# First full version of a gated cross-attention block with a top-2 mixture of experts, in raw Bass with hand-placed semaphores on all five engines

A Trainium2 kernel in raw Bass, reviewed for correctness before it was run.

## The reference

~~~python
import numpy as np
import jax
import jax.numpy as jnp
def _softmax(x, axis=-1):
    return jax.nn.softmax(x, axis=axis)
def _gelu(x):
    return jax.nn.gelu(x, approximate=True)
def _silu(x):
    return jax.nn.silu(x)
def _sigmoid(x):
    return jax.nn.sigmoid(x)
def _layernorm(x, axis=-1, eps=1e-05):
    m = jnp.mean(x, axis=axis, keepdims=True)
    v = jnp.var(x, axis=axis, keepdims=True)
    return (x - m) / jnp.sqrt(v + eps)
def _scatter_add(tgt, idx, src, axis=0):
    return tgt.at[idx].add(src)
def _segment_sum(src, seg, n):
    return jax.ops.segment_sum(src, seg, n)
kernel_name = 'mk_flamingo_gated_d1_seqx_r8_65a035'
def setup_inputs(seed: int=0):
    np.random.seed(seed)
    _w = jnp.asarray
    def _rec_inputs():
        import jax
        import jax.numpy as jnp
        _rk = jax.random.key(seed)
        x = -0.0002928 + 1 * jax.random.normal(jax.random.fold_in(_rk, 1), (4, 512, 128), jnp.float32)
        _lenS = 512 - jax.random.randint(jax.random.fold_in(_rk, 7), (4,), 0, max(1, 512 // 4) + 1, jnp.int32)
        _lenS2 = 77 - jax.random.randint(jax.random.fold_in(_rk, 8), (4,), 0, max(1, 77 // 4) + 1, jnp.int32)
        _ctx_1024P = jax.random.normal(jax.random.fold_in(_rk, 11), (4, 16, 128), jnp.float32)
        _ctx_1024c = jax.random.dirichlet(jax.random.fold_in(_rk, 511), 0.3 * jnp.ones((16,), jnp.float32), (4, 77))
        _ctx_1024t = jnp.einsum('bsk,bkd->bsd', _ctx_1024c, _ctx_1024P)
        _ctx_1024t = _ctx_1024t * jax.lax.rsqrt(jnp.mean(jnp.square(_ctx_1024t)) + 1e-12) * 0.953939
        ctx_1024 = 4.13588e-05 + 0.999923 * (_ctx_1024t + 0.3 * jax.random.normal(jax.random.fold_in(_rk, 611), (4, 77, 128), jnp.float32))
        _g = jax.random.normal(jax.random.fold_in(_rk, 9001), (2, 1), jnp.float32)
        _g = jnp.sign(_g) * jnp.maximum(jnp.abs(_g), 1.0) + (_g == 0) * 1.0
        g_xattn = _g[0]
        g_ffn = _g[1]
        return (x, ctx_1024, g_xattn, g_ffn)
    x, ctx_1024, g_xattn, g_ffn = _rec_inputs()
    def _L0_xattn_setup():
        import jax, jax.numpy as jnp
        import numpy as np
        HIDDEN = 128
        NUM_HEADS = 16
        HEAD_DIM = HIDDEN // NUM_HEADS
        key = jax.random.key(seed)
        k1, k2, k3, k4, k5, k6 = jax.random.split(key, 6)
        B, SQ, SKV = (4, 128, 256)
        s = HIDDEN ** (-0.5)
        return {'xq': jax.random.normal(k1, (B, SQ, HIDDEN), jnp.float32), 'xkv': jax.random.normal(k2, (B, SKV, HIDDEN), jnp.float32), 'Wq': jax.random.normal(k3, (HIDDEN, HIDDEN), jnp.float32) * s, 'Wkv': jax.random.normal(k4, (2 * HIDDEN, HIDDEN), jnp.float32) * s, 'Wout': jax.random.normal(k5, (HIDDEN, HIDDEN), jnp.float32) * s, 'bout': jax.random.normal(k6, (HIDDEN,), jnp.float32) * 0.01}
    _L0_xattn_all = _L0_xattn_setup()
    _L0_xattn_in = {k: v for k, v in _L0_xattn_all.items() if k in ('Wq', 'Wkv', 'Wout', 'bout')}
    del _L0_xattn_all
    def _L0_ffn_setup():
        import jax, jax.numpy as jnp
        import numpy as np
        D_MODEL, D_FF, N_EXPERTS, TOP_K = (128, 512, 8, 2)
        key = jax.random.key(seed)
        k0, k1, k2, k3 = jax.random.split(key, 4)
        x = jax.random.normal(k0, (2, 256, D_MODEL), dtype=jnp.float32)
        Wg = jax.random.normal(k1, (D_MODEL, N_EXPERTS), dtype=jnp.float32) * 0.02
        W1 = jax.random.normal(k2, (N_EXPERTS, D_MODEL, D_FF), dtype=jnp.float32) * 0.02
        b1 = jnp.zeros((N_EXPERTS, D_FF), dtype=jnp.float32)
        W2 = jax.random.normal(k3, (N_EXPERTS, D_FF, D_MODEL), dtype=jnp.float32) * 0.02
        b2 = jnp.zeros((N_EXPERTS, D_MODEL), dtype=jnp.float32)
        return {'x': x, 'Wg': Wg, 'W1': W1, 'b1': b1, 'W2': W2, 'b2': b2}
    _L0_ffn_all = _L0_ffn_setup()
    _L0_ffn_in = {k: v for k, v in _L0_ffn_all.items() if k in ('Wg', 'W1', 'b1', 'W2', 'b2')}
    del _L0_ffn_all
    return {'x': x, 'ctx_1024': ctx_1024, 'g_xattn': g_xattn, 'g_ffn': g_ffn, 'L0_xattn_Wq': _L0_xattn_in['Wq'], 'L0_xattn_Wkv': _L0_xattn_in['Wkv'], 'L0_xattn_Wout': _L0_xattn_in['Wout'], 'L0_xattn_bout': _L0_xattn_in['bout'], 'L0_ffn_Wg': _L0_ffn_in['Wg'], 'L0_ffn_W1': _L0_ffn_in['W1'], 'L0_ffn_b1': _L0_ffn_in['b1'], 'L0_ffn_W2': _L0_ffn_in['W2'], 'L0_ffn_b2': _L0_ffn_in['b2']}
def reference(x, ctx_1024, g_xattn, g_ffn, L0_xattn_Wq, L0_xattn_Wkv, L0_xattn_Wout, L0_xattn_bout, L0_ffn_Wg, L0_ffn_W1, L0_ffn_b1, L0_ffn_W2, L0_ffn_b2):
    import jax
    import jax.numpy as jnp
    def _L0_xattn_ref(xq, xkv, Wq, Wkv, Wout, bout):
        import jax, jax.numpy as jnp
        import numpy as np
        HIDDEN = 128
        NUM_HEADS = 16
        HEAD_DIM = HIDDEN // NUM_HEADS
        B, SQ, H = xq.shape
        SKV = xkv.shape[1]
        scale = HEAD_DIM ** (-0.5)
        q = (xq @ Wq.T).reshape(B, SQ, NUM_HEADS, HEAD_DIM)
        kv = (xkv @ Wkv.T).reshape(B, SKV, 2, NUM_HEADS, HEAD_DIM)
        k, v = (kv[:, :, 0], kv[:, :, 1])
        att = jax.nn.softmax(jnp.einsum('bxhd,byhd->bhxy', q, k) * scale, axis=-1)
        x = jnp.einsum('bhxy,byhd->bxhd', att, v).reshape(B, SQ, H)
        return x @ Wout.T + bout
    def _L0_ffn_ref(x, Wg, W1, b1, W2, b2):
        import jax, jax.numpy as jnp
        import numpy as np
        D_MODEL, D_FF, N_EXPERTS, TOP_K = (128, 512, 8, 2)
        B = x.shape[:-1]
        xs = x.reshape(-1, x.shape[-1])
        T = xs.shape[0]
        gate_logits = xs @ Wg
        weights, sel = jax.lax.top_k(gate_logits, TOP_K)
        weights = jax.nn.softmax(weights.astype(jnp.float32), axis=1).astype(x.dtype)
        h = jax.nn.relu(jnp.einsum('td,edf->etf', xs, W1) + b1[:, None, :])
        out_e = jnp.einsum('etf,efd->etd', h, W2) + b2[:, None, :]
        tok = jnp.arange(T)
        picked = out_e[sel, tok[:, None]]
        out = jnp.einsum('tk,tkd->td', weights, picked)
        return out.reshape(*B, x.shape[-1])
    x = x + jnp.tanh(g_xattn[0]) * _L0_xattn_ref(_layernorm(x, axis=-1), ctx_1024, L0_xattn_Wq, L0_xattn_Wkv, L0_xattn_Wout, L0_xattn_bout)
    x = x + jnp.tanh(g_ffn[0]) * _L0_ffn_ref(_layernorm(x, axis=-1), L0_ffn_Wg, L0_ffn_W1, L0_ffn_b1, L0_ffn_W2, L0_ffn_b2)
    return x
_drawn_inputs = setup_inputs
def setup_inputs(seed=0):
    import zlib
    import numpy as np
    out = dict(_drawn_inputs(seed))
    spreads = {'L0_ffn_b1': (0.0, 0.435), 'L0_ffn_b2': (0.0, 0.1)}
    factors = {'L0_xattn_bout': 5.188}
    for name, (base, spread) in spreads.items():
        noise = np.random.default_rng([zlib.crc32(name.encode()), seed]).standard_normal(out[name].shape)
        drawn = base * np.exp(spread * noise) if base else spread * noise
        out[name] = jnp.asarray(drawn.astype(out[name].dtype))
    for name, factor in factors.items():
        out[name] = (out[name] * factor).astype(out[name].dtype)
    return out
~~~

## The kernel

A first version; none has passed the check yet.

The kernel computes layernorm, 16-head cross-attention and the gated residual for 16 token tiles as a software pipeline across the engines. Projection and routing steps of the neighbouring batches are slotted in between attention tiles. Each token row is then scattered in DRAM to its two experts' regions, and 39 tiles of 128 rows run through the experts with register-indexed weights in a three-slot ring. Results are scattered back per token and choice, weighted by the softmax of the two logits and the tanh gate, and added to the residual.

~~~python
from contextlib import ExitStack
import numpy as np
import concourse.bass as bass
from concourse import mybir
P = 128
B, S, D = 4, 512, 128
KEYS, HEADS, HD = 77, 16, 8
T = S // P
TILES = B * T
GRP = 4
UNITS = HEADS // (2 * GRP)
HK = HEADS * KEYS
CH = -(-HK // P)
CROWS = [min(P, HK - P * c) for c in range(CH)]
H0 = [P * c // KEYS for c in range(CH)]
CHEADS = 3
VW = HD + 1
NMIN = 64
PTG = [range(0, 4), range(4, 8), range(8, CH)]
E, F, KF = 8, 512, 4
TOK = B * S
REG = TOK + P
PADROW = E * REG
ROWW = D + 1
NOWHERE = 1 << 20
NT = (2 * TOK + E * (P - 1)) // P
U = 3
_names = [("ident", P), ("upper", P), ("ones", P), ("kmask", HEADS), ("vmask", CH * CHEADS), ("ebase", E),
          ("desc", E), ("le", E * E), ("tile", NT * E), ("tile128", NT)]
CC, _o = {}, 0
for _n, _w in _names:
    CC[_n] = (_o, _o + _w)
    _o += _w
CW = _o
def constants():
    c = np.zeros((P, CW), np.float32)
    put = lambda n, a: c.__setitem__((slice(None), slice(*CC[n])), np.asarray(a, np.float32).reshape(-1, CC[n][1] - CC[n][0]))
    p = np.arange(P)
    put("ident", np.eye(P))
    put("upper", p[:, None] < p[None, :])
    put("ones", np.ones((P, P)))
    put("kmask", p[:, None] // HD == np.arange(HEADS))
    head = (P * np.arange(CH)[None, :, None] + p[:, None, None]) // KEYS
    want = np.array(H0)[None, :, None] + np.arange(CHEADS)
    put("vmask", (head == want) & (head < HEADS))
    put("ebase", np.tile(REG * np.arange(E), (P, 1)))
    put("desc", np.tile(E - np.arange(E), (P, 1)))
    put("le", np.tile((np.arange(E)[None, :] <= np.arange(E)[:, None]).reshape(-1), (P, 1)))
    put("tile", np.tile(np.repeat(np.arange(NT), E), (P, 1)))
    put("tile128", np.tile(P * np.arange(NT), (P, 1)))
    ids = 2 * (P * np.arange(TILES)[None, :, None] + p[:, None, None]) + np.arange(2)
    i = np.concatenate([ids.reshape(P, -1), np.zeros((P, D)), np.full((P, 1), NOWHERE)], 1)
    return c, i.astype(np.int32)
def flamingo(nc, x, ctx, g_x, g_f, wq, wkv, wout, bout, wg, w1, b1, w2, b2, cf, ci, out):
    f32, bf16, i32 = mybir.dt.float32, mybir.dt.bfloat16, mybir.dt.int32
    ALU, ACT, AX = mybir.AluOpType, mybir.ActivationFunctionType, mybir.AxisListType.X
    ds = bass.ds
    st = ExitStack()
    with st:
        sb = lambda n, s, d=f32: st.enter_context(nc.sbuf_tensor(n, s, d))
        pb = lambda n, s, d=f32: st.enter_context(nc.psum_tensor(n, s, d))
        sem = lambda n: st.enter_context(nc.semaphore(n))
        rows_dram = nc.dram_tensor("rows_by_expert", [PADROW + P, ROWW], f32, kind="Internal").ap()
        y_dram = nc.dram_tensor("expert_results", [2 * TOK, D], f32, kind="Internal").ap()
        cst = sb("cst", [P, CW])
        cint = sb("cint", [P, 2 * TILES + ROWW], i32)
        C = lambda n: cst[:, CC[n][0]:CC[n][1]]
        ident = C("ident")
        w_in = sb("w_in", [P, 4, D])
        wT = sb("wT", [P, 3 * D])
        wvT = sb("wvT", [P, D + NMIN])
        wg_sb = sb("wg_sb", [P, NMIN])
        gates = sb("gates", [P, 2])
        tg = sb("tg", [P, 2])
        bo = sb("bo", [P, D])
        tbo = sb("tbo", [P, D])
        w1_sb = sb("w1_sb", [P, E * F])
        w2_sb = sb("w2_sb", [P, KF, E * D])
        b1_bc = sb("b1_bc", [P, E * F])
        b2_bc = sb("b2_bc", [P, E * D])
        x_sb = sb("x_sb", [P, TILES, D])
        xb = sb("xb", [P, TILES, D])
        x1 = sb("x1", [P, TILES, D])
        ctx_sb = sb("ctx_sb", [KEYS, B, D])
        ctxT = sb("ctxT", [P, 3 * KEYS])
        kT = sb("kT", [P, KEYS])
        kblk = sb("kblk", [P, B, HK])
        vblk = sb("vblk", [P, B, CH, NMIN])
        stat1, mv1, rs1 = sb("stat1", [P, T, 6]), sb("mv1", [P, T, 2]), sb("rs1", [P, T])
        stat2, mv2, rs2 = sb("stat2", [P, T, 6]), sb("mv2", [P, T, 2]), sb("rs2", [P, T])
        root = sb("root", [P, 3, T])
        xn = sb("xn", [P, T, D])
        xnT = sb("xnT", [P, S])
        qT = sb("qT", [P, S])
        smax = sb("smax", [P, 2, HEADS])
        dif = sb("dif", [P, 2, HK])
        prob = sb("prob", [P, 2, HK])
        pT = sb("pT", [P, 2, CH * P])
        rsum = sb("rsum", [P, HEADS])
        attn = sb("attn", [P, T, D])
        attnT = sb("attnT", [P, S])
        xs = sb("xs", [P, T, D])
        xsT = sb("xsT", [P, S])
        lg = sb("lg", [P, T, E])
        top = sb("top", [P, 2, T])
        eq = sb("eq", [P, T, E])
        pick = sb("pick", [P, T])
        oh = sb("oh", [P, 2, T, E])
        ohb = sb("ohb", [P, T, E], bf16)
        ohsum = sb("ohsum", [P, T, E])
        carry = sb("carry", [P, E])
        carryb = sb("carryb", [P, E], bf16)
        csum = sb("csum", [P, E])
        upper_b, ones_b = sb("upper_b", [P, P], bf16), sb("ones_b", [P, P], bf16)
        pos = sb("pos", [P, T, E])
        posk = sb("posk", [P, 2, T, E])
        slotf = sb("slotf", [P, 2 * T])
        slot = sb("slot", [P, 2 * T], i32)
        rows = sb("rows", [P, 2, T, ROWW])
        gap = sb("gap", [P, TILES])
        wts = sb("wts", [P, 4, TILES])
        tb = sb("tb", [P, 4, E])
        tbi = sb("tbi", [P, 3, E], i32)
        cmp = sb("cmp", [P, 3, NT * E])
        tj = sb("tj", [P, 4, NT])
        tab = sb("tab", [P, 2, NT], i32)
        xg = sb("xg", [P, U, ROWW])
        xgT = sb("xgT", [P, U, P])
        h1 = sb("h1", [P, U, F])
        hT = sb("hT", [P, U, F])
        yt = sb("yt", [P, U, D])
        dest = sb("dest", [P, U], i32)
        yy = kblk[:].rearrange("p b n -> p (b n)")[:, 0:TILES * 2 * D].rearrange("p (b t d) -> p b t d", b=B, t=T)
        acc, res = xb, x_sb
        sc_ps = pb("sc_ps", [P, 4, 512])
        pt_ps = pb("pt_ps", [P, 2, 512])
        o_ps = pb("o_ps", [P, 512])
        m_ps = pb("m_ps", [P, 512])
        up_ps, ht_ps = sc_ps[:, 0, :], sc_ps[:, 1, :]
        xt_ps, y_ps = pt_ps[:, 0, 0:P], pt_ps[:, 1, 0:D]
        ld_c, ld_w, ld_g, ld_wg, ld_e = (sem(n) for n in ("ld_c", "ld_w", "ld_g", "ld_wg", "ld_e"))
        ld_x = [sem(f"ld_x{b}") for b in range(B)]
        ld_ctx = sem("ld_ctx")
        set_p = sem("set_p")
        tanh_done = sem("tanh_done")
        d = sem("d")
        xn_done = sem("xn_done")
        xs_done = sem("xs_done")
        id_done = sem("id_done")
        m_full = sem("m_full")
        m_read = sem("m_read")
        k_done = sem("k_done")
        xb_done = sem("xb_done")
        sc_full = sem("sc_full")
        sc_read = sem("sc_read")
        pr_done = sem("pr_done")
        pt_full = sem("pt_full")
        pt_read = sem("pt_read")
        pv_done = sem("pv_done")
        o_read = sem("o_read")
        cast_done = sem("cast_done")
        rank_full = sem("rank_full")
        rank_read = sem("rank_read")
        slots_done = sem("slots_done")
        rows_done = sem("rows_done")
        p_step = sem("p_step")
        scat = sem("scat")
        cnt_full = sem("cnt_full")
        tab_done = sem("tab_done")
        padded = sem("padded")
        x_tile = [sem(f"x_tile{u}") for u in range(U)]
        y_out = [sem(f"y_out{u}") for u in range(U)]
        xt_full, xt_read = sem("xt_full"), sem("xt_read")
        up_full, h_done = sem("up_full"), sem("h_done")
        ht_full, ht_read = sem("ht_full"), sem("ht_read")
        dn_full, y_done = sem("dn_full"), sem("y_done")
        exp_w = sem("exp_w")
        wts_done = sem("wts_done")
        ld_y = [sem(f"ld_y{b}") for b in range(B)]
        res_done = sem("res_done")
        stored = sem("stored")
        block = st.enter_context(nc.Block())
        def tile(i, c):
            return i * U + c, c % U, i + c // U
        PREP = ["ctx", "k", "v", "xn", "q"]
        POST = ["attn", "out", "xs", "logit", "rank"]
        def early(n):
            b, t = divmod(n, T)
            return [("q", b + 1)] if t == T - 1 and b + 1 < B else []
        def late(n):
            b, t = divmod(n, T)
            before = [("ctx",), ("k",), ("v", "xn"), ()][t] if b + 1 < B else ()
            after = [("attn",), ("out",), ("xs",), ("logit", "rank")][t] if b else ()
            return [(s, b + 1) for s in before] + [(s, b - 1) for s in after]
        order = [("w", 0)] + [(s, 0) for s in PREP]
        for n in range(TILES):
            order += early(n) + late(n)
        order += [(s, B - 1) for s in POST]
        M = {s: i + 1 for i, s in enumerate(s for s in order if s[0] != "rank")}
        @block.sync
        def _(sp):
            sp.dma_start(x_sb[:, 0:T, :], x[0].rearrange("(t p) d -> p t d", p=P)).then_inc(ld_x[0], 16)
            sp.dma_start(cst[:], cf).then_inc(ld_c, 16)
            sp.dma_start(ctx_sb[:], ctx.rearrange("b k d -> k b d")).then_inc(ld_ctx, 16)
            sp.dma_start(wg_sb[:, 0:E], wg).then_inc(ld_wg, 16)
            for b in range(1, B):
                sp.dma_start(x_sb[:, T * b:T * b + T, :], x[b].rearrange("(t p) d -> p t d", p=P)).then_inc(ld_x[b], 16)
            sp.dma_start(w1_sb[:].rearrange("p (e f) -> p e f", e=E), w1.rearrange("e d f -> d e f")).then_inc(ld_e, 16)
            for k in range(KF):
                sp.dma_start(w2_sb[:, k, :].rearrange("p (e d) -> p e d", e=E),
                             w2[:, k * P:k * P + P, :].rearrange("e f d -> f e d")).then_inc(ld_e, 16)
            sp.dma_start(b1_bc[:], b1.rearrange("e f -> (e f)").rearrange("(o n) -> o n", o=1).to_broadcast([P, E * F])).then_inc(ld_e, 16)
            sp.dma_start(b2_bc[:], b2.rearrange("e f -> (e f)").rearrange("(o n) -> o n", o=1).to_broadcast([P, E * D])).then_inc(ld_e, 16)
            pad = cint[:, 2 * TILES:].bitcast(f32)
            sp.wait_ge(ld_c, 32)
            sp.dma_start(rows_dram[PADROW:PADROW + P, :], pad).then_inc(padded, 16)
            sp.wait_ge(tab_done, 1)
            for e in range(E):
                tail = sp.value_load(tbi[0:1, 2, e:e + 1], min_val=REG * e, max_val=REG * e + TOK)
                sp.dma_start(rows_dram[ds(tail, P), :], pad).then_inc(padded, 16)
            sp.wait_ge(padded, 16 * (E + 1))
            sp.wait_ge(scat, 16 * 2 * TILES)
            def load(i, c, first):
                j, u, _ = tile(i, c)
                if not first:
                    sp.wait_ge(xt_full, j - U + 1)
                    sp.wait_ge(id_done, j - U + 1)
                row = sp.value_load(tab[0:1, 1, ds(j, 1)], min_val=0, max_val=PADROW)
                sp.dma_start(xg[:, u, :], rows_dram[ds(row, P), :]).then_inc(x_tile[u], 16)
            for u in range(U):
                load(0, u, True)
            with sp.Fori(0, NT // U - 1) as i:
                for c in range(U, 2 * U):
                    load(i, c, False)
            for u in range(U):
                sp.wait_ge(y_out[u], 16 * (NT // U))
            for b in range(B):
                sp.dma_start(yy[:, b, :, :], y_dram[2 * S * b:2 * S * (b + 1), :]
                             .rearrange("(t p k) d -> p t (k d)", p=P, k=2)).then_inc(ld_y[b], 16)
            for b in range(B):
                sp.wait_ge(res_done, b + 1)
                sp.dma_start(out[b].rearrange("(t p) d -> p t d", p=P), res[:, T * b:T * b + T, :]).then_inc(stored, 16)
            sp.wait_ge(stored, 16 * B)
        @block.tensor
        def _(pe):
            def use(step):
                if M[step] > 1:
                    pe.wait_ge(m_read, M[step] - 1)
            def misc(name, b):
                if name == "rank":
                    pe.wait_ge(cast_done, b + 1)
                    if b:
                        pe.wait_ge(rank_read, b)
                    r = o_ps[:, 256:256 + T * E]
                    pe.matmul(r, upper_b[:], ohb[:].rearrange("p t e -> p (t e)"), start=True, stop=False, skip_group_check=True)
                    for k in range(1, T):
                        pe.matmul(r[:, k * E:], ones_b[:], ohb[:, 0:T - k, :].rearrange("p t e -> p (t e)"),
                                  start=False, stop=False, skip_group_check=True)
                    for k in range(T):
                        mm = pe.matmul(r[:, k * E:k * E + E], ones_b[:], carryb[:], start=False, stop=k == T - 1, skip_group_check=True)
                    mm.then_inc(rank_full, 1)
                    return
                use((name, b))
                if name == "ctx":
                    if b == 0:
                        pe.wait_ge(ld_ctx, 16)
                    mm = pe.transpose(m_ps[:, 0:KEYS], ctx_sb[:, b, :], ident[0:KEYS, 0:KEYS])
                elif name == "k":
                    mm = pe.matmul(m_ps[:, 0:KEYS], wT[:, D:2 * D], ctxT[:, 0:KEYS], start=True, stop=True)
                elif name == "v":
                    if b == 0:
                        pe.wait_ge(set_p, 3)
                    for c in range(CH):
                        o = P * c % KEYS
                        mm = pe.matmul(m_ps[0:P, c * CHEADS * HD:c * CHEADS * HD + NMIN], ctxT[:, o:o + P],
                                       wvT[:, H0[c] * HD:H0[c] * HD + NMIN], start=True, stop=True, skip_group_check=True)
                elif name in ("xn", "attn", "xs"):
                    if name == "attn":
                        pe.wait_ge(o_read, T * (b + 1))
                    else:
                        pe.wait_ge(xn_done if name == "xn" else xs_done, b + 1)
                    src = {"xn": xn, "attn": attn, "xs": xs}[name]
                    for t in range(T):
                        mm = pe.transpose(m_ps[:, t * P:t * P + P], src[:, t, :], ident)
                elif name == "q":
                    mm = pe.matmul(m_ps[:], wT[:, 0:D], xnT[:], start=True, stop=True)
                elif name == "out":
                    for t in range(T):
                        mm = pe.matmul(m_ps[:, t * P:t * P + P], attnT[:, t * P:t * P + P], wT[:, 2 * D:], start=True, stop=True, skip_group_check=True)
                elif name == "logit":
                    if b == 0:
                        pe.wait_ge(ld_wg, 16)
                    for t in range(T):
                        mm = pe.matmul(m_ps[:, t * NMIN:t * NMIN + NMIN], xsT[:, t * P:t * P + P], wg_sb[:], start=True, stop=True, skip_group_check=True)
                mm.then_inc(m_full, 1)
            def scores(n):
                b, t = divmod(n, T)
                pe.wait_ge(m_read, M["q", b])
                pe.wait_ge(k_done, b + 1)
                for u in range(UNITS):
                    i = n * UNITS + u
                    if i >= 2:
                        pe.wait_ge(sc_read, i - 1)
                    for g in range(2):
                        h = (2 * u + g) * GRP * KEYS
                        mm = pe.matmul(sc_ps[:, 2 * (i % 2) + g, 0:GRP * KEYS], qT[:, t * P:t * P + P],
                                       kblk[:, b, h:h + GRP * KEYS], start=True, stop=True)
                    mm.then_inc(sc_full, 1)
            def values(n):
                b, t = divmod(n, T)
                pe.wait_ge(pr_done, n + 1)
                for g, cs in enumerate(PTG):
                    i = n * len(PTG) + g
                    if i >= 2:
                        pe.wait_ge(pt_read, i - 1)
                    for k, c in enumerate(cs):
                        mm = pe.transpose(pt_ps[0:CROWS[c], i % 2, k * P:k * P + P], prob[:, n % 2, c * P:c * P + CROWS[c]], ident)
                    mm.then_inc(pt_full, 1)
                if n >= 1:
                    pe.wait_ge(o_read, n)
                if t == 0:
                    pe.wait_ge(m_read, M["v", b])
                for g, cs in enumerate(PTG):
                    pe.wait_ge(pt_read, n * len(PTG) + g + 1)
                    for c in cs:
                        mm = pe.matmul(o_ps[:, H0[c] * VW:H0[c] * VW + NMIN], pT[0:CROWS[c], n % 2, c * P:c * P + P],
                                       vblk[0:CROWS[c], b, c, :],
                                       start=c == 0, stop=c == CH - 1, skip_group_check=True)
                mm.then_inc(pv_done, 1)
            pe.wait_ge(ld_c, 32)
            pe.wait_ge(ld_w, 48)
            for k in range(4):
                mm = pe.transpose(m_ps[:, k * D:k * D + D], w_in[:, k, :], ident)
            mm.then_inc(m_full, 1)
            for name in PREP:
                misc(name, 0)
            scores(0)
            for n in range(TILES):
                for step in early(n):
                    misc(*step)
                if n + 1 < TILES:
                    scores(n + 1)
                for step in late(n):
                    misc(*step)
                values(n)
            for name in POST:
                misc(name, B - 1)
            pe.wait_ge(rank_read, B)
            pe.wait_ge(cast_done, B + 1)
            pe.matmul(o_ps[:, 256:256 + E], ones_b[:], carryb[:], start=True, stop=True).then_inc(cnt_full, 1)
            def x_turn(i, c):
                j, u, w = tile(i, c)
                pe.wait_ge(x_tile[u], 16 * (w + 1))
                if c:
                    pe.wait_ge(xt_read, j)
                pe.transpose(xt_ps, xg[:, u, 0:D], ident).then_inc(xt_full, 1)
            def up(i, c):
                j, u, w = tile(i, c)
                ex = pe.value_load(tab[0:1, 0, ds(j, 1)], min_val=0, max_val=E - 1)
                pe.wait_ge(xt_read, j + 1)
                if c:
                    pe.wait_ge(h_done, j)
                pe.matmul(up_ps, xgT[:, u, :], w1_sb[:, ds(ex * F, F)], start=True, stop=True).then_inc(up_full, 1)
            def h_turn(i, c):
                j, u, w = tile(i, c)
                pe.wait_ge(h_done, j + 1)
                for k in range(KF):
                    mm = pe.transpose(ht_ps[:, k * P:k * P + P], h1[:, u, k * P:k * P + P], ident)
                mm.then_inc(ht_full, 1)
            def down(i, c):
                j, u, w = tile(i, c)
                ex = pe.value_load(tab[0:1, 0, ds(j, 1)], min_val=0, max_val=E - 1)
                pe.wait_ge(ht_read, j + 1)
                if c:
                    pe.wait_ge(y_done, j)
                for k in range(KF):
                    mm = pe.matmul(y_ps, hT[:, u, k * P:k * P + P], w2_sb[:, k, ds(ex * D, D)], start=k == 0, stop=k == KF - 1)
                mm.then_inc(dn_full, 1)
            def step(i, c, turn=True):
                h_turn(i, c - 1)
                if turn:
                    x_turn(i, c + 1)
                up(i, c)
                down(i, c - 1)
            pe.wait_ge(tab_done, 1)
            pe.wait_ge(ld_e, 16 * (3 + KF))
            x_turn(0, 0)
            x_turn(0, 1)
            up(0, 0)
            step(0, 1)
            with pe.Fori(0, NT // U - 1) as i:
                for c in range(2, 2 + U):
                    step(i, c)
            step(NT // U - 1, 2, turn=False)
            h_turn(NT // U - 1, 2)
            down(NT // U - 1, 2)
        @block.scalar
        def _(act):
            act.dma_start(w_in[:, 0, :], wq).then_inc(ld_w, 16)
            act.dma_start(w_in[:, 1:3, :], wkv.rearrange("(k o) i -> o k i", k=2)).then_inc(ld_w, 16)
            act.dma_start(w_in[:, 3, :], wout).then_inc(ld_w, 16)
            act.dma_start(cint[:], ci).then_inc(ld_c, 16)
            act.dma_start(gates[:, 0:1], g_x.rearrange("(o n) -> o n", o=1).to_broadcast([P, 1])).then_inc(ld_g, 16)
            act.dma_start(gates[:, 1:2], g_f.rearrange("(o n) -> o n", o=1).to_broadcast([P, 1])).then_inc(ld_g, 16)
            act.dma_start(bo[:], bout.rearrange("(o n) -> o n", o=1).to_broadcast([P, D])).then_inc(ld_g, 16)
            act.wait_ge(ld_g, 48)
            act.activation(tg[:], gates[:], ACT.Tanh).then_inc(tanh_done, 1)
            def misc(name, b):
                if name in ("ctx", "out", "v", "logit", "rank"):
                    return
                act.wait_ge(m_full, M[name, b])
                if name == "k":
                    if b:
                        act.wait_ge(k_done, b)
                    act.activation(kT[:], m_ps[:, 0:KEYS], ACT.Copy).then_inc(m_read, 1)
                elif name == "q":
                    if b:
                        act.wait_ge(sc_full, UNITS * T * b)
                    act.activation(qT[:], m_ps[:], ACT.Copy).then_inc(m_read, 1)
                else:
                    dst = {"xn": xnT, "attn": attnT, "xs": xsT}[name]
                    act.activation(dst[:], m_ps[:], ACT.Copy).then_inc(m_read, 1)
            def exps(n):
                act.wait_ge(sc_read, UNITS * (n + 1))
                if n >= 2:
                    act.wait_ge(pt_full, len(PTG) * (n - 1))
                act.activation(prob[:, n % 2, :], dif[:, n % 2, :], ACT.Exp).then_inc(pr_done, 1)
            def evac(n):
                if n >= 2:
                    act.wait_ge(pv_done, n - 1)
                for g, cs in enumerate(PTG):
                    i = n * len(PTG) + g
                    act.wait_ge(pt_full, i + 1)
                    full = [c for c in cs if CROWS[c] == P]
                    w = len(full) * P
                    o = cs[0] * P
                    a = act.activation(pT[:, n % 2, o:o + w], pt_ps[:, i % 2, 0:w], ACT.Copy)
                    if len(full) < len(cs):
                        r = CROWS[-1]
                        a = act.activation(pT[0:r, n % 2, o + w:o + w + P], pt_ps[0:r, i % 2, w:w + P], ACT.Copy)
                    a.then_inc(pt_read, 1)
            for name in PREP:
                misc(name, 0)
            exps(0)
            for n in range(TILES):
                for step in early(n):
                    misc(*step)
                if n + 1 < TILES:
                    exps(n + 1)
                for step in late(n):
                    misc(*step)
                evac(n)
            for name in POST:
                misc(name, B - 1)
            act.wait_ge(slots_done, B)
            act.activation(wts[:, 0, :], gap[:], ACT.Exp).then_inc(exp_w, 1)
            def x_copy(i, c):
                j, u, w = tile(i, c)
                act.wait_ge(xt_full, j + 1)
                if c >= U:
                    act.wait_ge(up_full, j - U + 1)
                act.activation(xgT[:, u, :], xt_ps, ACT.Copy).then_inc(xt_read, 1)
            def relu(i, c):
                j, u, w = tile(i, c)
                act.wait_ge(ht_full, j + 1)
                if c >= U:
                    act.wait_ge(dn_full, j - U + 1)
                act.activation(hT[:, u, :], ht_ps, ACT.Relu).then_inc(ht_read, 1)
            def step(i, c):
                relu(i, c - 1)
                x_copy(i, c + 1)
            x_copy(0, 0)
            x_copy(0, 1)
            for c in range(1, U + 1):
                step(0, c)
            with act.Fori(0, NT // U - 2) as i:
                for c in range(U + 1, 2 * U + 1):
                    step(i, c)
            step(NT // U - 2, U + 1)
            relu(NT // U - 2, U + 1)
            relu(NT // U - 2, U + 2)
        @block.vector
        def _(dve):
            n_d = [0]
            def do(ins):
                n_d[0] += 1
                ins.then_inc(d, 1)
                dve.wait_ge(d, n_d[0])
            def read_m(ins):
                ins.then_inc(m_read, 1)
            def inverse_root(y, var):
                v, h, a = root[:, 0, :], root[:, 1, :], root[:, 2, :]
                do(dve.tensor_scalar(v, var, 1e-5, None, ALU.add))
                dve.tensor_scalar(h, v, -0.5, None, ALU.mult)
                do(dve.tensor_single_scalar(a.bitcast(i32), v.bitcast(i32), 1, ALU.logical_shift_right))
                do(dve.tensor_scalar(y.bitcast(i32), a.bitcast(i32), -1.0, float(0x5F3759DF), ALU.mult, ALU.add))
                for _ in range(3):
                    do(dve.tensor_tensor(a, y, y, ALU.mult))
                    do(dve.tensor_tensor(a, a, h, ALU.mult))
                    do(dve.scalar_tensor_tensor(y, a, 1.5, y, ALU.add, ALU.mult))
            def layernorm(src, stat, mv, rs, dst, signal):
                for t in range(T):
                    last = dve.bn_stats(stat[:, t, :], src[:, t, :])
                do(last)
                for t in range(T):
                    last = dve.bn_aggr(mv[:, t, :], stat[:, t, :])
                do(last)
                inverse_root(rs[:], mv[:, :, 1])
                for t in range(T):
                    last = dve.tensor_scalar(dst[:, t, :], src[:, t, :], mv[:, t, 0:1], rs[:, t:t + 1], ALU.subtract, ALU.mult)
                last.then_inc(signal, 1)
            def ln1(b):
                dve.wait_ge(ld_x[b], 16)
                if b:
                    dve.wait_ge(m_full, M["xn", b - 1])
                layernorm(x_sb[:, T * b:T * b + T, :], stat1, mv1, rs1, xn, xn_done)
            def misc(name, b):
                if name == "ctx":
                    dve.wait_ge(m_full, M[name, b])
                    for k in range(3):
                        last = dve.tensor_copy(ctxT[:, k * KEYS:k * KEYS + KEYS], m_ps[:, 0:KEYS])
                    read_m(last)
                    ln1(b)
                elif name == "v":
                    dve.wait_ge(m_full, M[name, b])
                    v = vblk[:, b, :, 0:CHEADS * VW].rearrange("p c (h w) -> p c h w", w=VW)
                    read_m(dve.tensor_tensor(v[:, :, :, 0:HD], m_ps[:, 0:CH * CHEADS * HD].rearrange("p (c h w) -> p c h w", h=CHEADS, w=HD),
                                             C("vmask").rearrange("p (c h) -> p c h", c=CH).unsqueeze(3).to_broadcast([P, CH, CHEADS, HD]), ALU.mult))
                elif name == "out":
                    dve.wait_ge(m_full, M[name, b])
                    dve.wait_ge(xb_done, b + 1)
                    dve.tensor_tensor(x1[:, T * b:T * b + T, :].rearrange("p t d -> p (t d)"), m_ps[:],
                                      xb[:, T * b:T * b + T, :].rearrange("p t d -> p (t d)"), ALU.add).then_inc(m_read, 1)
                    dve.wait_ge(m_read, M[name, b])
                    if b:
                        dve.wait_ge(m_full, M["xs", b - 1])
                        dve.wait_ge(rows_done, b)
                    layernorm(x1[:, T * b:T * b + T, :], stat2, mv2, rs2, xs, xs_done)
                elif name == "logit":
                    dve.wait_ge(m_full, M[name, b])
                    lgp = m_ps[:, 0:T * NMIN].rearrange("p (t n) -> p t n", n=NMIN)[:, :, 0:E]
                    dve.tensor_copy(lg[:], lgp).then_inc(m_read, 1)
                    dve.wait_ge(m_read, M[name, b])
                    bc = lambda a: a.unsqueeze(2).to_broadcast([P, T, E])
                    desc = C("desc").unsqueeze(1).to_broadcast([P, T, E])
                    for k in range(2):
                        do(dve.tensor_reduce(top[:, k, :], lg[:], AX, ALU.max))
                        do(dve.tensor_tensor(eq[:], lg[:], bc(top[:, k, :]), ALU.is_equal))
                        do(dve.tensor_tensor(eq[:], eq[:], desc, ALU.mult))
                        do(dve.tensor_reduce(pick[:], eq[:], AX, ALU.max))
                        do(dve.tensor_tensor(oh[:, k, :, :], desc, bc(pick[:]), ALU.is_equal))
                        if k == 0:
                            do(dve.scalar_tensor_tensor(lg[:], oh[:, 0, :, :], -3e38, lg[:], ALU.mult, ALU.add))
                    dve.tensor_tensor(gap[:, T * b:T * b + T], top[:, 1, :], top[:, 0, :], ALU.subtract)
                    if b:
                        dve.wait_ge(rank_full, b)
                    dve.tensor_copy(carryb[:], carry[:])
                    do(dve.tensor_tensor(ohsum[:], oh[:, 0, :, :], oh[:, 1, :, :], ALU.add))
                    dve.tensor_copy(ohb[:], ohsum[:]).then_inc(cast_done, 1)
                    do(dve.tensor_reduce(csum[:], ohsum[:].rearrange("p t e -> p e t"), AX, ALU.add))
                    do(dve.tensor_tensor(carry[:], carry[:], csum[:], ALU.add))
                elif name == "rank":
                    dve.wait_ge(rank_full, b + 1)
                    dve.tensor_tensor(pos[:], o_ps[:, 256:256 + T * E].rearrange("p (t e) -> p t e", e=E),
                                      C("ebase").unsqueeze(1).to_broadcast([P, T, E]), ALU.add).then_inc(rank_read, 1)
                    dve.wait_ge(rank_read, b + 1)
                    for k in range(2):
                        last = dve.tensor_tensor(posk[:, k, :, :], oh[:, k, :, :], pos[:], ALU.mult)
                    do(last)
                    do(dve.tensor_reduce(slotf[:], posk[:].rearrange("p k t e -> p (k t) e"), AX, ALU.add))
                    if b:
                        dve.wait_ge(scat, 16 * 2 * T * b)
                    dve.tensor_copy(slot[:], slotf[:]).then_inc(slots_done, 1)
            def softmax(n):
                for u in range(UNITS):
                    i = n * UNITS + u
                    dve.wait_ge(sc_full, i + 1)
                    s = sc_ps[:, 2 * (i % 2):2 * (i % 2) + 2, 0:GRP * KEYS].rearrange("p g (h k) -> p g h k", k=KEYS)
                    m = smax[:, u, 0:2 * GRP].rearrange("p (g h) -> p g h", g=2)
                    do(dve.tensor_reduce(m, s, AX, ALU.max))
                    if u == 0 and n >= 2:
                        dve.wait_ge(pr_done, n - 1)
                    o = dif[:, n % 2, u * 2 * GRP * KEYS:(u + 1) * 2 * GRP * KEYS].rearrange("p (g h k) -> p g h k", g=2, k=KEYS)
                    dve.tensor_tensor(o, s, m.unsqueeze(3).to_broadcast([P, 2, GRP, KEYS]), ALU.subtract).then_inc(sc_read, 1)
            def normalise(n):
                b, t = divmod(n, T)
                dve.wait_ge(pv_done, n + 1)
                if t == 0 and b:
                    dve.wait_ge(m_full, M["attn", b - 1])
                ov = o_ps[:, 0:HEADS * VW].rearrange("p (h w) -> p h w", w=VW)
                do(dve.reciprocal(rsum[:], ov[:, :, HD]))
                dve.tensor_tensor(attn[:, t, :].rearrange("p (h w) -> p h w", w=HD), ov[:, :, 0:HD],
                                  rsum[:].unsqueeze(2).to_broadcast([P, HEADS, HD]), ALU.mult).then_inc(o_read, 1)
            do(dve.memset(carry[:], 0.0))
            ln1(0)
            dve.wait_ge(ld_c, 32)
            dve.tensor_copy(upper_b[:], C("upper"))
            do(dve.tensor_copy(ones_b[:], C("ones")))
            dve.wait_ge(set_p, 3)
            for b in range(B):
                last = dve.tensor_copy(vblk[:, b, :, 0:CHEADS * VW].rearrange("p c (h w) -> p c h w", w=VW)[:, :, :, HD],
                                       C("vmask").rearrange("p (c h) -> p c h", c=CH))
            do(last)
            dve.wait_ge(tanh_done, 1)
            dve.wait_ge(m_full, 1)
            dve.tensor_scalar(wT[:, 0:D], m_ps[:, 0:D], float(HD) ** -0.5, None, ALU.mult)
            dve.tensor_copy(wT[:, D:2 * D], m_ps[:, D:2 * D])
            dve.tensor_copy(wvT[:, 0:D], m_ps[:, 2 * D:3 * D])
            read_m(dve.tensor_scalar(wT[:, 2 * D:], m_ps[:, 3 * D:], tg[:, 0:1], None, ALU.mult))
            dve.wait_ge(m_full, M["ctx", 0])
            for k in range(3):
                last = dve.tensor_copy(ctxT[:, k * KEYS:k * KEYS + KEYS], m_ps[:, 0:KEYS])
            read_m(last)
            misc("v", 0)
            softmax(0)
            for n in range(TILES):
                for step in early(n):
                    misc(*step)
                if n + 1 < TILES:
                    softmax(n + 1)
                for step in late(n):
                    misc(*step)
                normalise(n)
            for name in POST:
                misc(name, B - 1)
            dve.tensor_copy(carryb[:], carry[:]).then_inc(cast_done, 1)
            dve.wait_ge(cnt_full, 1)
            cnt = o_ps[:, 256:256 + E]
            dve.tensor_tensor(tbi[:, 2, :], cnt, C("ebase"), ALU.add)
            do(dve.tensor_scalar(tbi[:, 0, :], cnt, float(P - 1), None, ALU.add))
            do(dve.tensor_single_scalar(tbi[:, 1, :], tbi[:, 0, :], 7, ALU.logical_shift_right))
            do(dve.tensor_copy(tb[:, 0, :], tbi[:, 1, :]))
            do(dve.tensor_tensor(cmp[:, 0, 0:E * E].rearrange("p (a b) -> p a b", a=E), C("le").rearrange("p (a b) -> p a b", a=E),
                                 tb[:, 0, :].unsqueeze(1).to_broadcast([P, E, E]), ALU.mult))
            do(dve.tensor_reduce(tb[:, 1, :], cmp[:, 0, 0:E * E].rearrange("p (a b) -> p a b", a=E), AX, ALU.add))
            je = lambda a: a.rearrange("p (j e) -> p j e", e=E)
            jb = lambda a: a.unsqueeze(1).to_broadcast([P, NT, E])
            do(dve.tensor_tensor(je(cmp[:, 1, :]), jb(tb[:, 1, :]), je(C("tile")), ALU.is_le))
            do(dve.tensor_tensor(je(cmp[:, 2, :]), je(cmp[:, 1, :]), jb(tb[:, 0, :]), ALU.mult))
            do(dve.tensor_reduce(tj[:, 0, :], je(cmp[:, 1, :]), AX, ALU.add))
            do(dve.tensor_reduce(tj[:, 1, :], je(cmp[:, 2, :]), AX, ALU.add))
            do(dve.scalar_tensor_tensor(tj[:, 2, :], tj[:, 1, :], -float(P), C("tile128"), ALU.mult, ALU.add))
            do(dve.scalar_tensor_tensor(tj[:, 3, :], tj[:, 0, :], float(REG), tj[:, 2, :], ALU.mult, ALU.add))
            dve.tensor_scalar(tab[:, 1, :], tj[:, 3, :], float(PADROW), None, ALU.min)
            dve.tensor_scalar(tab[:, 0, :], tj[:, 0, :], float(E - 1), None, ALU.min).then_inc(tab_done, 1)
            dve.wait_ge(exp_w, 1)
            do(dve.tensor_scalar(wts[:, 1, :], wts[:, 0, :], 1.0, None, ALU.add))
            do(dve.reciprocal(wts[:, 1, :], wts[:, 1, :]))
            do(dve.tensor_scalar(wts[:, 2, :], wts[:, 1, :], tg[:, 1:2], None, ALU.mult))
            dve.tensor_tensor(wts[:, 3, :], wts[:, 0, :], wts[:, 2, :], ALU.mult).then_inc(wts_done, 1)
            dve.wait_ge(tab_done, 1)
            dve.wait_ge(ld_e, 16 * (3 + KF))
            def hidden(i, c):
                j, u, w = tile(i, c)
                ex = dve.value_load(tab[0:1, 0, ds(j, 1)], min_val=0, max_val=E - 1)
                dve.wait_ge(up_full, j + 1)
                if c >= U:
                    dve.wait_ge(ht_full, j - U + 1)
                dve.tensor_tensor(h1[:, u, :], up_ps, b1_bc[:, ds(ex * F, F)], ALU.add).then_inc(h_done, 1)
            def result(i, c):
                j, u, w = tile(i, c)
                ex = dve.value_load(tab[0:1, 0, ds(j, 1)], min_val=0, max_val=E - 1)
                dve.wait_ge(dn_full, j + 1)
                if c >= U:
                    dve.wait_ge(y_out[u], 16 * w)
                dve.tensor_tensor(yt[:, u, :], y_ps, b2_bc[:, ds(ex * D, D)], ALU.add).then_inc(y_done, 1)
            def step(i, c):
                hidden(i, c)
                result(i, c - 1)
            hidden(0, 0)
            for c in range(1, U + 1):
                step(0, c)
            with dve.Fori(0, NT // U - 2) as i:
                for c in range(U + 1, 2 * U + 1):
                    step(i, c)
            step(NT // U - 2, U + 1)
            step(NT // U - 2, U + 2)
            result(NT // U - 2, U + 2)
            for b in range(B):
                dve.wait_ge(ld_y[b], 16)
                for t in range(T):
                    n = T * b + t
                    last = dve.scalar_tensor_tensor(acc[:, n, :], yy[:, b, t, 0:D], wts[:, 2, n:n + 1], x1[:, n, :], ALU.mult, ALU.add)
                do(last)
                for t in range(T):
                    n = T * b + t
                    last = dve.scalar_tensor_tensor(res[:, n, :], yy[:, b, t, D:2 * D], wts[:, 3, n:n + 1], acc[:, n, :], ALU.mult, ALU.add)
                last.then_inc(res_done, 1)
        @block.gpsimd
        def _(pool):
            pool.memset(wvT[:, D:], 0.0).then_inc(set_p, 1)
            pool.memset(wg_sb[:, E:], 0.0).then_inc(set_p, 1)
            pool.memset(vblk[:], 0.0).then_inc(set_p, 1)
            steps = [0]
            def done(ins):
                steps[0] += 1
                ins.then_inc(p_step, 1)
                pool.wait_ge(p_step, steps[0])
            def k_block(b):
                pool.wait_ge(m_read, M["k", b])
                pool.tensor_tensor(kblk[:, b, :].rearrange("p (h k) -> p h k", k=KEYS), kT[:].unsqueeze(1).to_broadcast([P, HEADS, KEYS]),
                                   C("kmask").unsqueeze(2).to_broadcast([P, HEADS, KEYS]), ALU.mult).then_inc(k_done, 1)
            def with_bias(b):
                pool.wait_ge(ld_x[b], 16)
                pool.tensor_tensor(xb[:, T * b:T * b + T, :], x_sb[:, T * b:T * b + T, :],
                                   tbo[:].unsqueeze(1).to_broadcast([P, T, D]), ALU.add).then_inc(xb_done, 1)
            def send(b):
                pool.wait_ge(xs_done, b + 1)
                if b:
                    pool.wait_ge(scat, 16 * 2 * T * b)
                for k in range(2):
                    pool.tensor_copy(rows[:, k, :, 0:D], xs[:])
                    last = pool.tensor_copy(rows[:, k, :, D:ROWW].bitcast(i32),
                                            cint[:, 2 * T * b:2 * T * b + 2 * T].rearrange("p (t k) -> p t k", k=2)[:, :, k:k + 1])
                last.then_inc(rows_done, 1)
                pool.wait_ge(rows_done, b + 1)
                pool.wait_ge(slots_done, b + 1)
                for k in range(2):
                    for t in range(T):
                        pool.indirect_dma_start(out=rows_dram, out_offset=bass.IndirectOffsetOnAxis(ap=slot[:, k * T + t:k * T + t + 1], axis=0),
                                                in_=rows[:, k, t, :], in_offset=None, bounds_check=PADROW + P - 1, oob_is_err=False).then_inc(scat, 16)
            pool.wait_ge(ld_c, 32)
            pool.wait_ge(tanh_done, 1)
            done(pool.tensor_scalar(tbo[:], bo[:], tg[:, 0:1], None, ALU.mult))
            k_block(0)
            with_bias(0)
            for b in range(1, B):
                k_block(b)
                with_bias(b)
                if b >= 2:
                    send(b - 2)
            send(B - 2)
            send(B - 1)
            pool.wait_ge(tab_done, 1)
            def ids(i, c):
                j, u, w = tile(i, c)
                pool.wait_ge(x_tile[u], 16 * (w + 1))
                if c >= U:
                    pool.wait_ge(y_out[u], 16 * w)
                at = xg[:, u, D:ROWW].bitcast(i32)
                pool.tensor_tensor(dest[:, u:u + 1], at, cint[:, 2 * TILES:2 * TILES + 1], ALU.add).then_inc(id_done, 1)
            def y_send(i, c):
                j, u, w = tile(i, c)
                n = j + 1 if isinstance(i, int) else pool.snap(j + 1)
                pool.wait_ge(id_done, n)
                pool.wait_ge(y_done, n)
                pool.reg_add(sent, sent, 1)
                pool.indirect_dma_start(out=y_dram, out_offset=bass.IndirectOffsetOnAxis(ap=dest[:, u:u + 1], axis=0),
                                        in_=yt[:, u, :], in_offset=None, bounds_check=2 * TOK - 1, oob_is_err=False).then_inc(y_out[u], 16)
            sent = pool.alloc_register("sent")
            pool.reg_mov(sent, 0)
            ids(0, 0)
            for c in range(2):
                ids(0, c + 1)
                y_send(0, c)
            with pool.Fori(0, NT // U - 1) as i:
                for c in range(2, 2 + U):
                    ids(i, c + 1)
                    y_send(i, c)
            y_send(NT // U - 1, 2)
_INS = ["x", "ctx_1024", "g_xattn", "g_ffn", "L0_xattn_Wq", "L0_xattn_Wkv", "L0_xattn_Wout", "L0_xattn_bout",
        "L0_ffn_Wg", "L0_ffn_W1", "L0_ffn_b1", "L0_ffn_W2", "L0_ffn_b2"]
_OUTS = [((B, S, D), "float32")]
def kernel(**inputs):
    import numpy as _np
    import concourse.bacc as _bacc
    from concourse import mybir as _mybir
    from concourse.bass_utils import run_bass_kernel_spmd as _run
    nc = _bacc.Bacc("TRN2", target_bir_lowering=False, num_devices=1)
    arrays, args = {}, []
    given = [(n, _np.ascontiguousarray(inputs[n])) for n in _INS]
    for name, a in given + list(zip(("constants", "integers"), constants())):
        arrays[f"in_{name}_dram"] = a
        args.append(nc.dram_tensor(f"in_{name}_dram", a.shape, _mybir.dt.from_np(a.dtype), kind="ExternalInput").ap())
    for i, (shape, dtype) in enumerate(_OUTS):
        dt = _mybir.dt.from_np(_np.dtype(dtype))
        args.append(nc.dram_tensor(f"out_{i}_dram", shape, dt, kind="ExternalOutput").ap())
    flamingo(nc, *args)
    r = _run(nc, [arrays], core_ids=[0])
    return r.results[0]["out_0_dram"]
~~~

## The check

The check is the build for the chip, then a run in the instruction-level simulator with its race detector on. The run must end, and the outputs must be finite and agree with the reference within bounds. The ways it can end:

A. it passes
B. a data race: two accesses to the same memory (SBUF, PSUM or DRAM) that nothing orders, a PSUM bank conflict among them
C. a semaphore race: a wait that different increments can meet, or an increment or clear that is not ordered with a wait and can change what the wait sees
D. deadlock or hang: instructions wait on each other for ever, whether the build finds the cycle, the simulator stops, or the run times out
E. NaN or inf turns up in an output or on the way
F. wrong values: finite, but they differ from the reference by more than the check allows
G. a read of memory that was never written or still holds another tile's data, or an access out of bounds
H. the build refuses the kernel: no space, an operand or instruction that the hardware rules do not allow, or a check of the builder such as low-precision accumulation
I. the chip stops the program with an error

## The review, before the run

**Least trusted: the bank `o_ps`.** The eight PSUM banks are all taken (`sc_ps` 4, `pt_ps` 2, `o_ps`, `m_ps`). The routing prefix sums therefore share a bank with the attention output: `r = o_ps[:, 256:256 + T * E]` against `o_ps[:, H0[c] * VW:H0[c] * VW + NMIN]`, columns 0..189.

- **Into rank.** PE waits `cast_done`, which DVE raises after `normalise(n-1)` in program order. The earlier `o_ps` reads are therefore finished.
- **Out of rank.** At n = 7, 11 and 15, `late(n)` ends with `("logit", "rank")` and PE goes straight on to `values(n)`.
  - DVE reads columns 256..287 with `dve.tensor_tensor(pos[:], o_ps[:, 256:...` and raises `rank_read`.
  - Before its `o_ps` matmuls, `values(n)` waits on four things. `pr_done` n+1 comes from ACT one trip earlier. `pt_read` comes from ACT. `o_read` n is raised by `normalise(n-1)`, before the rank read. `m_read` is waited on only at t = 0.
  - None of these follows the rank read. On PE, `rank_read` is awaited only by the next batch's rank and by the count matmul.
- A PE write and a DVE read of one bank, on all four quadrants, are therefore unordered. The columns are disjoint, but the Trainium skill's PSUM page says that different columns of the same bank and quadrant still collide, and that guarding must be by bank.
- In time, DVE probably reads well before PE has finished ten transposes and waited for ACT's copies. Only a detector that works by ordering at bank granularity reports this.

**`m_ps`.** Every step waits `m_read >= M-1`, and `M` follows the same order on PE, ACT and DVE. ACT and DVE both increment `m_read`, but each increment needs `m_full` of its own step, so the increments form a chain. Safe.

**Attention buffers.**
- `sc_ps`: unit i waits `sc_read` i-1.
- `pt_ps`: group i waits `pt_read` i-1.
- `prob`, `dif` and `pT` have two slots, guarded by `pt_full`, `pr_done` and `pv_done`.
- `qT` waits `sc_full` 8b, `kT` waits `k_done` b, and `attn` waits `m_full` of the previous batch.
- `xs` waits for both the PE transpose and `rows_done`.

**Pool order.** `k_block(3)` comes after `send(0)`, which needs `slots_done` 1 from n = 7. Scores need `k_block(3)` at n = 11. `out(b)` needs `rows_done` b, which `send(b-1)` raises before it waits for slots. No cycle found.

**Expert loop counts.** NT = 5112 // 128 = 39 = 13 × 3.
- SP loads 3 + 12·3.
- PE turns 3 + 36 and runs 39 ups and 39 downs.
- ACT relus 3 + 33 + 3.
- DVE hidden is 4 + 33 + 2.
- Pool sends 2 + 36 + 1.
- Ring reuse: `xg` waits `xt_full` and `id_done`, `xgT` waits `up_full`, `hT` waits `dn_full`, `h1` waits `ht_full`, and `yt` and `dest` wait `y_out[u]` at 16·w. `ht_ps` is protected because `down(j-1)` precedes `h_turn(j)`. The four working banks are distinct.

**DMA counts.** `ld_e` 7·16, `scat` 32·16, `padded` 9·16 and `y_out` 13·16 per slot all match. Partial `scat` waits cover everything issued so far.

**DRAM rows.** Each region has 2048 + 128 rows, and the pad at `tail` covers the last tile. Unused tiles clamp to `PADROW`, which is written. Every `y_dram` row is written once. Scatters and pads touch disjoint actual addresses.

**Same-engine DVE dependencies.** Most of these go through `do` or a wait on the instruction's own semaphore. `wts[:, 3, :]` is covered through the later `y_done`/`y_out` chain.

**Values and shapes.** H0·9 + 64 ends at 190, ctxT's largest slice ends at 204 of 231, and vblk padding is zeroed. Chunk order makes the overlapping V columns right. Expert counts are exact in bf16 and fp32. Three Newton steps suffice for the inverse root. The mask -3e38 stays finite.

**Space.** About 48.4k words, near 190 KiB per partition, fits. Operands use at most three free dimensions. The register-indexed operands and the unused `sent` counter carry a small build risk.

A 34%, B 49%, C 3%, D 4%, E 1%, F 3%, G 2%, H 3%, I 1%

Forecast: B

## The result

The version failed with a data race.

~~~text
PsumBankConflict: PSUM bank conflict (core 0): PE WRITE(o_ps) and the earlier DVE READ(o_ps) both use PSUM bank 6, partitions 0-31, and nothing orders them: the earlier instruction is DVE instruction #193 and engine PE is only synchronized with DVE instructions through #190. Two engines may not access one 2048-byte PSUM bank within the same 32-partition quadrant at the same time, reads included and whether or not their bytes overlap (here partitions 0-127 on DVE and 0-127 on PE): the bank is one single-ported RAM per partition and the hardware does not arbitrate. On trn2 the NEFF runs to completion and NRT reports TRAINIUM_NC_ERROR_TYPE_PSUM_COLLISION (NRT_EXEC_COMPLETED_WITH_ERR, code 1004), a colliding read can return corrupted data and a colliding Activation or DVE write is mostly dropped; measured for every pairing of a PE write, an Activation read or write and a DVE read or write in one block, clean across quadrants and across banks. Order the two with a semaphore wait, or put them on different banks. (neuron-cc's scheduler fences such pairs, in a pass concourse does not run; Tile serializes the accesses to each PSUM bank.)
Prior Instruction I-2208 : DVE TensorTensor wait:S[rank_full]>=1 out=[dt.float32@pos_set:[[32, 128], [1, 32]]] in=[dt.float32@o_ps_set+256:[[512, 128], [1, 32]], dt.float32@cst_set+430:[[861, 128], [0, 4], [1, 8]]] op=AluOpType.add  update:S[rank_read]++1
Current Instruction I-714 :  PE Matmult wait:S[pt_read]>=22 out=[dt.float32@o_ps_set:[[512, 128], [1, 64]]] in=[dt.float32@vblk_set+640:[[2560, 128], [1, 64]], dt.float32@pT_set+1280:[[2560, 128], [1, 128]]] start_tensor_calc=True stop_tensor_calc=False tile_size=(128, 128) tile_position=(0, 0) 
~~~

## The repair

A later version passed the same check. Against the failing version:

~~~diff
--- before.py
+++ after.py
@@ -159,13 +159,10 @@
         pv_done = sem("pv_done")
         o_read = sem("o_read")
         cast_done = sem("cast_done")
-        rank_full = sem("rank_full")
-        rank_read = sem("rank_read")
         slots_done = sem("slots_done")
         rows_done = sem("rows_done")
         p_step = sem("p_step")
         scat = sem("scat")
-        cnt_full = sem("cnt_full")
         tab_done = sem("tab_done")
         padded = sem("padded")
         x_tile = [sem(f"x_tile{u}") for u in range(U)]
@@ -196,7 +193,7 @@
         for n in range(TILES):
             order += early(n) + late(n)
         order += [(s, B - 1) for s in POST]
-        M = {s: i + 1 for i, s in enumerate(s for s in order if s[0] != "rank")}
+        M = {s: i + 1 for i, s in enumerate(order + [("count", 0)])}
         @block.sync
         def _(sp):
             sp.dma_start(x_sb[:, 0:T, :], x[0].rearrange("(t p) d -> p t d", p=P)).then_inc(ld_x[0], 16)
@@ -249,16 +246,15 @@
             def misc(name, b):
                 if name == "rank":
                     pe.wait_ge(cast_done, b + 1)
-                    if b:
-                        pe.wait_ge(rank_read, b)
-                    r = o_ps[:, 256:256 + T * E]
+                    use((name, b))
+                    r = m_ps[:, 0:T * E]
                     pe.matmul(r, upper_b[:], ohb[:].rearrange("p t e -> p (t e)"), start=True, stop=False, skip_group_check=True)
                     for k in range(1, T):
                         pe.matmul(r[:, k * E:], ones_b[:], ohb[:, 0:T - k, :].rearrange("p t e -> p (t e)"),
                                   start=False, stop=False, skip_group_check=True)
                     for k in range(T):
                         mm = pe.matmul(r[:, k * E:k * E + E], ones_b[:], carryb[:], start=False, stop=k == T - 1, skip_group_check=True)
-                    mm.then_inc(rank_full, 1)
+                    mm.then_inc(m_full, 1)
                     return
                 use((name, b))
                 if name == "ctx":
@@ -345,9 +341,9 @@
                 values(n)
             for name in POST:
                 misc(name, B - 1)
-            pe.wait_ge(rank_read, B)
+            use(("count", 0))
             pe.wait_ge(cast_done, B + 1)
-            pe.matmul(o_ps[:, 256:256 + E], ones_b[:], carryb[:], start=True, stop=True).then_inc(cnt_full, 1)
+            pe.matmul(m_ps[:, 0:E], ones_b[:], carryb[:], start=True, stop=True).then_inc(m_full, 1)
             def x_turn(i, c):
                 j, u, w = tile(i, c)
                 pe.wait_ge(x_tile[u], 16 * (w + 1))
@@ -553,17 +549,17 @@
                             do(dve.scalar_tensor_tensor(lg[:], oh[:, 0, :, :], -3e38, lg[:], ALU.mult, ALU.add))
                     dve.tensor_tensor(gap[:, T * b:T * b + T], top[:, 1, :], top[:, 0, :], ALU.subtract)
                     if b:
-                        dve.wait_ge(rank_full, b)
+                        dve.wait_ge(m_full, M["rank", b - 1])
                     dve.tensor_copy(carryb[:], carry[:])
                     do(dve.tensor_tensor(ohsum[:], oh[:, 0, :, :], oh[:, 1, :, :], ALU.add))
                     dve.tensor_copy(ohb[:], ohsum[:]).then_inc(cast_done, 1)
                     do(dve.tensor_reduce(csum[:], ohsum[:].rearrange("p t e -> p e t"), AX, ALU.add))
                     do(dve.tensor_tensor(carry[:], carry[:], csum[:], ALU.add))
                 elif name == "rank":
-                    dve.wait_ge(rank_full, b + 1)
-                    dve.tensor_tensor(pos[:], o_ps[:, 256:256 + T * E].rearrange("p (t e) -> p t e", e=E),
-                                      C("ebase").unsqueeze(1).to_broadcast([P, T, E]), ALU.add).then_inc(rank_read, 1)
-                    dve.wait_ge(rank_read, b + 1)
+                    dve.wait_ge(m_full, M[name, b])
+                    dve.tensor_tensor(pos[:], m_ps[:, 0:T * E].rearrange("p (t e) -> p t e", e=E),
+                                      C("ebase").unsqueeze(1).to_broadcast([P, T, E]), ALU.add).then_inc(m_read, 1)
+                    dve.wait_ge(m_read, M[name, b])
                     for k in range(2):
                         last = dve.tensor_tensor(posk[:, k, :, :], oh[:, k, :, :], pos[:], ALU.mult)
                     do(last)
@@ -624,8 +620,8 @@
             for name in POST:
                 misc(name, B - 1)
             dve.tensor_copy(carryb[:], carry[:]).then_inc(cast_done, 1)
-            dve.wait_ge(cnt_full, 1)
-            cnt = o_ps[:, 256:256 + E]
+            dve.wait_ge(m_full, M["count", 0])
+            cnt = m_ps[:, 0:E]
             dve.tensor_tensor(tbi[:, 2, :], cnt, C("ebase"), ALU.add)
             do(dve.tensor_scalar(tbi[:, 0, :], cnt, float(P - 1), None, ALU.add))
             do(dve.tensor_single_scalar(tbi[:, 1, :], tbi[:, 0, :], 7, ALU.logical_shift_right))
@@ -744,11 +740,11 @@
                 n = j + 1 if isinstance(i, int) else pool.snap(j + 1)
                 pool.wait_ge(id_done, n)
                 pool.wait_ge(y_done, n)
-                pool.reg_add(sent, sent, 1)
+                pool.reg_add(bound, last, 1)
                 pool.indirect_dma_start(out=y_dram, out_offset=bass.IndirectOffsetOnAxis(ap=dest[:, u:u + 1], axis=0),
-                                        in_=yt[:, u, :], in_offset=None, bounds_check=2 * TOK - 1, oob_is_err=False).then_inc(y_out[u], 16)
-            sent = pool.alloc_register("sent")
-            pool.reg_mov(sent, 0)
+                                        in_=yt[:, u, :], in_offset=None, bounds_check=bound, oob_is_err=False).then_inc(y_out[u], 16)
+            last, bound = pool.alloc_register("last_result"), pool.alloc_register("bound")
+            pool.reg_mov(last, 2 * TOK - 2)
             ids(0, 0)
             for c in range(2):
                 ids(0, c + 1)
~~~

## Which parts matter

Each of these was run through the same check:

- the repair without its part at lines 162 to 163 (from `rank_full = sem("rank_full")`) of the failing version: passed the check

## Why

**The fault.** Two unrelated streams share the PSUM bank `o_ps`. The attention output uses `o_ps[:, H0[c] * VW:H0[c] * VW + NMIN]`, columns 0 to 189. The routing prefix sums use `r = o_ps[:, 256:256 + T * E]`, columns 256 to 287. The columns never overlap, but bank and partitions are the same, and after the rank read only the bytes keep the two apart.

**Locating the message.** The PE instruction waits for `pt_read` 22. In `values(n)` the wait is `n * len(PTG) + g + 1` with three groups, so n = 7 and g = 0. The operand offsets agree: `vblk` +640 is batch 1, chunk 0, and `pT` +1280 is buffer 7 % 2. This is the first attention-value matmul of `values(7)`. The DVE instruction waits for `rank_full` 1, so it is the `pos` read of `("rank", 0)`.

**Order on PE.** For n = 7, `late(7)` ends with `("logit", 0)` and `("rank", 0)`, and `values(7)` follows. The rank matmuls wait for `cast_done` 1 and then increment `rank_full`. `values(7)` then goes through these waits before it writes `o_ps`:
- `pr_done` 8 comes from ACT's `exps(7)`, which ran in trip 6.
- `pt_read` 20 and 21 come from ACT's `evac(6)`, and `pt_read` 22 from its `evac(7)`. The last DVE work ACT waited for by then is `softmax(8)`, which DVE runs before `late(7)`.
- `o_read` 7 comes from `normalise(6)`.
- `m_read` for `v` is awaited only at t = 0.

None of these follows the `pos` read. That read raises `rank_read`, but PE's first wait on it is in `("rank", 1)`, in `late(11)`, after the write. PE therefore knows DVE only up to the cast that raised `cast_done`. After that cast DVE issues the `csum` reduce, the `carry` add and the `pos` read, which agrees with #190 and #193 in the message.

**What removes it.** Three changes work together.
- The rank and count outputs move to `m_ps[:, 0:T * E]` and `m_ps[:, 0:E]`.
- Both become numbered steps, through `enumerate(order + [("count", 0)])`.
- They use the `m_ps` handshake: `use(...)` before the write and `m_full` after it. The rank read also raises `m_read`; the count, the last step on `m_ps`, raises none.

Now `("rank", 0)` waits for the logit read. The next step on `m_ps`, `("ctx", 3)` in `late(8)`, waits for the rank read. `o_ps` is left with one writer and one reader stream, guarded by `pv_done` and `o_read`. This is a real ordering, so it cures the fault.

The changed wait before `carryb` is overwritten, `dve.wait_ge(m_full, M["rank", b - 1])`, is the old `rank_full` wait under its new name.

**What has nothing to do with it.** Deleting the declarations of `rank_full` and `rank_read` is tidying: the repair without that part passed. The register change in `y_send` touches no PSUM. It replaces an unused counter and passes `bound`, which works out to 2 * TOK - 1, the same value as the literal before.

**What is not settled.** The move to `m_ps` without the register change was not run, so whether that change was needed for the pass is open. The same pattern recurs at n = 11 and n = 15, but the tool stopped at the first instance. A smaller repair would keep the layout and make `values(n)` wait for `rank_read` b before its first `o_ps` matmul when t = 3 and b > 0; not run.

## On a chip

It can do harm: the Trainium skill's PSUM page says a TensorE write and a VectorE read in one bank and quadrant at the same time raise `PSUM_COLLISION` (status 1004) and can give the reader wrong data, disjoint columns included. Here the wrong data would be `pos`, from which the scatter rows are computed. Whether the two overlap in time on silicon is not shown; the program only fails to forbid it.

## The review in hindsight

The review was right and named the pair the tool reported. The deciding step was listing what `values(n)` waits for after the rank step and finding that "None of these follows the rank read." It then noted that on PE `rank_read` is awaited only by the next batch's rank and by the count matmul.

One weakness is the 34% left on a pass. It appears to rest on "DVE probably reads well before PE has finished ten transposes" and on doubt about a detector working at bank granularity. Likely timing is not an order, and the page the review had just named already makes bank and quadrant the unit to guard. With the missing edge established, the forecast could have been firmer.

## What to carry to other kernels

When a small result is parked in the spare columns of a PSUM bank that another stream uses, list every engine that touches that bank and check an order between each pair on different engines, whatever the columns. A semaphore raised by the reader counts only if the next writer of the bank waits on it, directly or through a chain of other waits; a wait one batch later does nothing for the writes in between. The version that put the small result under the existing write-and-read handshake of another bank, with the register change beside it, passed the check here.
